# A change to a kernel

A Trainium2 kernel in Tile. Each change is traced through the code before it is run; then its result is given, and at the end why.

## The inputs

From the reference program:

~~~python
kernel_name = 'mk_conv_seq_d2_conv_nchw512_da11cf'
def setup_inputs(seed: int = 0):
    np.random.seed(seed)
    _w = jnp.asarray
    def _rec_inputs():
        import jax
        import jax.numpy as jnp
        _gk = jax.random.key(seed)
        x = -0.0002928 + 1 * jax.random.normal(jax.random.fold_in(_gk, 1), (8, 512, 32, 32), jnp.float32)
        return x
    x = _rec_inputs()
    def _L0_conv_setup():
        import jax, jax.numpy as jnp
        import numpy as np
        import math
        C = 512
        NUM_HEADS = 8
        HEAD_DIM = C // NUM_HEADS
        GROUPS = 8
        EPS = 1e-05
        key = jax.random.key(seed)
        ks = jax.random.split(key, 7)
        B, H, W = (8, 32, 32)
        x = jax.random.normal(ks[0], (B, C, H, W), dtype=jnp.float32)
        gn_scale = jax.random.normal(ks[1], (C,), dtype=jnp.float32) * 0.02 + 1.0
        gn_bias = jax.random.normal(ks[2], (C,), dtype=jnp.float32) * 0.02
        qkv_w = jax.random.normal(ks[3], (3 * C, C), dtype=jnp.float32) / math.sqrt(C)
        qkv_b = jax.random.normal(ks[4], (3 * C,), dtype=jnp.float32) * 0.02
        proj_w = jax.random.normal(ks[5], (C, C), dtype=jnp.float32) / math.sqrt(C)
        proj_b = jax.random.normal(ks[6], (C,), dtype=jnp.float32) * 0.02
        return {'x': x, 'gn_scale': gn_scale, 'gn_bias': gn_bias, 'qkv_w': qkv_w, 'qkv_b': qkv_b, 'proj_w': proj_w, 'proj_b': proj_b}
    _L0_conv_all = _L0_conv_setup()
    _L0_conv_in = {k: v for k, v in _L0_conv_all.items() if k in ('gn_scale', 'gn_bias', 'qkv_w', 'qkv_b', 'proj_w', 'proj_b', )}
    del _L0_conv_all
    def _L1_conv_setup():
        import jax, jax.numpy as jnp
        import numpy as np
        NUM_HEADS = 8
        NUM_GROUPS = 32
        EPS = 1e-05
        key = jax.random.key(seed)
        ks = jax.random.split(key, 7)
        B, C, H, W = (8, 512, 32, 32)
        x = jax.random.normal(ks[0], (B, C, H, W), dtype=jnp.float32)
        gn_w = jnp.ones((C,), dtype=jnp.float32)
        gn_b = jnp.zeros((C,), dtype=jnp.float32)
        qkv_w = jax.random.normal(ks[1], (3 * C, C), dtype=jnp.float32) * (1.0 / np.sqrt(C))
        qkv_b = jnp.zeros((3 * C,), dtype=jnp.float32)
        proj_w = jax.random.normal(ks[2], (C, C), dtype=jnp.float32) * (1.0 / np.sqrt(C))
        proj_b = jnp.zeros((C,), dtype=jnp.float32)
        return {'x': x, 'gn_w': gn_w, 'gn_b': gn_b, 'qkv_w': qkv_w, 'qkv_b': qkv_b, 'proj_w': proj_w, 'proj_b': proj_b}
    _L1_conv_all = _L1_conv_setup()
    _L1_conv_in = {k: v for k, v in _L1_conv_all.items() if k in ('gn_w', 'gn_b', 'qkv_w', 'qkv_b', 'proj_w', 'proj_b', )}
    del _L1_conv_all
    return {
        "x": x,
        "L0_conv_gn_scale": _L0_conv_in["gn_scale"],
        "L0_conv_gn_bias": _L0_conv_in["gn_bias"],
        "L0_conv_qkv_w": _L0_conv_in["qkv_w"],
        "L0_conv_qkv_b": _L0_conv_in["qkv_b"],
        "L0_conv_proj_w": _L0_conv_in["proj_w"],
        "L0_conv_proj_b": _L0_conv_in["proj_b"],
        "L1_conv_gn_w": _L1_conv_in["gn_w"],
        "L1_conv_gn_b": _L1_conv_in["gn_b"],
        "L1_conv_qkv_w": _L1_conv_in["qkv_w"],
        "L1_conv_qkv_b": _L1_conv_in["qkv_b"],
        "L1_conv_proj_w": _L1_conv_in["proj_w"],
        "L1_conv_proj_b": _L1_conv_in["proj_b"],
    }
~~~

## The kernel

This version passes the check below. Parts that the changes do not touch are left out, as marked.

~~~python
import math
from collections import deque
from contextlib import ExitStack
from functools import partial
import concourse.bass as bass
import concourse.tile as tile
from concourse import mybir
from concourse.bass import ts
from concourse.masks import make_identity
F32 = mybir.dt.float32
I32 = mybir.dt.int32
AF = mybir.ActivationFunctionType
ALU = mybir.AluOpType
AX = mybir.AxisListType
DEP = mybir.DependencyInfo(mybir.DependencyClass.Sync, mybir.DependencyReason.DATA)
P = 128
HEADS = 8
EPS = 1e-5
GROUPS = (8, 32)
GAMMA, BETA, QB, KB, VB, PB = range(6)
SUM_MIN, SUM_MAX = 2.0**-20, 2.0**60
def name_of(i):
    return getattr(i, "ins", i).name
def fast_path(ctx, tc, x, qkv_wT, proj_wT, vecs, groups, out, flag):
    nc = tc.nc
    B, C, N = x.shape
    CC = C // P
    D = C // HEADS
    NT = N // P
    FD = 512
    NH = N // FD
    H = P // 2
    FD2 = FD // 2
    BL = 32
    SCALE = 1.0 / math.sqrt(D)
    INNER = {"q": (2, 5, 4, 3), "k": (1, 2, 7, 5, 4, 3), "o": (2, 3, 4)}
    assert D == H and C == FD
    def pool(name, bufs, **kw):
        return ctx.enter_context(tc.tile_pool(name=name, bufs=bufs, **kw))
    const = pool("const", 1)
    wpool = pool("wpool", 1)
    xnpool = pool("xnpool", 1)
    aopool = pool("aopool", 1)
# ... lines 44 to 46 left out
    accpool = pool("accpool", 2)
    tpool = pool("tpool", 1)
    tmppool = pool("tmppool", 1)
    trpool = pool("trpool", 2)
    rbpool = pool("rbpool", 1)
    small = pool("small", 2)
# ... lines 53 to 55 left out
    sbank = [ps.tile([P, 2, FD], F32, tag=f"s{i}", name=f"s{i}") for i in range(2)]
    apair = [ps.tile([P, 2, FD], F32, tag=f"a{i}", name=f"a{i}") for i in range(2)]
    abank = [apair[i // 2][:, i % 2, :] for i in range(4)]
    turns = [t[:, i, :] for i in range(2) for t in (*sbank, *apair)]
    vec = const.tile([P, 2, 6, CC], F32, name="vec")
    gmat = const.tile([P, 2, P], F32, name="gmat")
    ones = const.tile([P, H], F32, name="ones")
    half = const.tile([P, CC], F32, name="half")
    okay = const.tile([P, 2 * BL], F32, name="okay")
    asum = const.tile([P, 2 * B * CC], F32, name="asum")
    inner_left = [
        {
            sel: mids.tile([P, len(ks), 3, P], F32, tag=f"il{sel}{l}", name=f"il{sel}{l}")
# ... lines 69 to 72 left out
    mid = [mids.tile([C, N], F32, tag=f"mid{b}", name=f"mid{b}") for b in range(B)]
    units = [(l, b) for l in range(2) for b in range(B)]
    def gate(*insts):
        n = nc.tensor.nop(nofuse=True)
        n = getattr(n, "ins", n)
        for i in insts:
            tc.add_manual_dep(n, name_of(i), DEP, reason="tiles of the PE run independently")
    def load_x(u, tiles, first=0):
        l, b = units[u]
        src = x[b] if l == 0 else mid[b]
        for c, t in enumerate(tiles, first):
            nc.sync.dma_start(t, src[c * P : (c + 1) * P, :])
    def load_xn(u):
        t = xnpool.tile([P, CC, N], F32, tag="xn", name=f"xn_{u}")
        load_x(u, [t[:, c, :] for c in range(CC)])
        return t
    def load_res(u):
        tiles = [ppool.tile([P, N], F32, tag="p", name=f"x_{u}_{c}") for c in range(CC)]
        load_x(u, tiles)
        return tiles
    def load_weights(l, which=range(3), after=None):
        mats = []
        src = qkv_wT[l].rearrange("(c p) o -> p c o", p=P)
        for i in which:
            a = wpool.tile([P, CC, C], F32, tag=f"w{i}", name=f"w{i}_{l}")
            n = nc.sync.dma_start(a, src[:, :, i * C : (i + 1) * C])
            if after is not None:
                tc.add_manual_dep(
                    getattr(n, "ins", n), name_of(after), DEP, reason="x comes first"
                )
                after = None
            mats.append(a)
        return mats
    def mix_weights(l, mats, engine, first=0):
        lefts, parts = [], []
        add, sub = engine.tensor_add, engine.tensor_sub
        for i, a in enumerate(mats, first):
            a11, a12 = a[:, :2, :FD2], a[:, 2:, :FD2]
            a21, a22 = a[:, :2, FD2:], a[:, 2:, FD2:]
            s1, s2, s4 = (
                wpool.tile([P, 2, FD2], F32, tag=f"s{k}w{i}", name=f"s{k}w{i}_{l}")
                for k in (1, 2, 4)
            )
            parts += [
                partial(add, s1, a21, a22), partial(sub, s2, s1, a11),
                partial(sub, a21, a11, a21), partial(sub, s4, a12, s2),
            ]
            lefts.append({1: a11, 2: a12, 3: s4, 4: a22, 5: s1, 6: s2, 7: a21})
        return lefts, parts
    def mix_right(name, low, high):
        b11, b12 = low[:, :, :FD], low[:, :, FD:]
        b21, b22 = high[:, :, :FD], high[:, :, FD:]
        factors = {1: b11, 2: b21, 3: b22, 7: b12}
        def part(i):
            if i == 0:
                for k, n in ((5, 1), (6, 2), (4, 4)):
                    factors[k] = tpool.tile([P, 2, FD], F32, tag=f"{name[0]}{n}", name=f"{name}_t{n}")
            t1, t2, t4 = (factors[k] for k in (5, 6, 4))
            nc.vector.tensor_sub(
                *((t1, b12, b11), (t2, b22, t1), (t4, b21, t2), (b12, b22, b12))[i]
            )
        return factors, [partial(part, i) for i in range(4)]
    def mix_inner(b, t, engine):
        b11, b12 = b[:, 0, :FD2], b[:, 0, FD2:]
        b21, b22 = b[:, 1, :FD2], b[:, 1, FD2:]
        t1, t2, t3, t4 = (t[:, i, :] for i in range(4))
        sub = engine.tensor_sub
        return {1: b11, 2: b21, 3: b22, 4: t4, 5: t1, 6: t2, 7: t3}, [
            partial(sub, t1, b12, b11), partial(sub, t2, b22, t1),
            partial(sub, t3, b22, b12), partial(sub, t4, b21, t2),
        ]
    def inner_lefts(k, left, made):
        a11, a12 = left[:, 0, :P], left[:, 1, :P]
        a21, a22 = left[:, 0, P:], left[:, 1, P:]
        s1, s2, s4 = made
        return {1: a11, 2: a12, 3: s4, 4: a22, 5: s1, 6: s2, 7: a21}
    def mix_inner_in(b, t, engine):
        sub = engine.tensor_sub
        b11, b12 = b[:, 0, :FD2], b[:, 0, FD2:]
        b21, b22 = b[:, 1, :FD2], b[:, 1, FD2:]
        t1, t2, t4 = (t[:, i, :] for i in range(3))
        sub(t1, b12, b11)
        sub(t2, b22, t1)
        sub(b12, b22, b12)
        sub(t4, b21, t2)
        return {1: b11, 2: b21, 3: b22, 4: t4, 5: t1, 6: t2, 7: b12}
    def mix_inner_left(l, lefts):
        sub = nc.gpsimd.tensor_sub
        def part(sel, n, k, room, after=None):
            left = lefts[sel][k]
            s1, s2, s4 = (room[:, j * P : (j + 1) * P] for j in range(3))
            a11, a12 = left[:, 0, :P], left[:, 1, :P]
            a21, a22 = left[:, 0, P:], left[:, 1, P:]
            first = nc.gpsimd.tensor_add(s1, a21, a22)
            first = getattr(first, "ins", first)
            if after is not None:
                tc.add_manual_dep(first, name_of(after), DEP, reason="spread over attention")
            sub(s2, s1, a11)
            sub(a21, a11, a21)
            sub(s4, a12, s2)
            nc.sync.dma_start(inner_left[l][sel][:, n], room.rearrange("p (s o) -> p s o", s=3))
        return [partial(part, sel, n, k) for sel in lefts for n, k in enumerate(INNER[sel])]
    def left_rooms(name, pool, tag, cols):
        t = pool.tile([P, cols], F32, tag=tag, name=name)
        return [t[:, i : i + 3 * P] for i in range(0, cols - 3 * P + 1, 3 * P)]
    def load_inner_left(u):
        l, _ = units[u]
        flat = vpool.tile([P, NT, C], F32, tag="v", name=f"il_{u}").rearrange("p t o -> p (t o)")
        made, end = {}, 0
        for sel in "qk":
            ks = INNER[sel]
            first, end = end, end + len(ks) * 3 * P
            part = flat[:, first:end].rearrange("p (k s o) -> p k s o", s=3, o=P)
            nc.sync.dma_start(part, inner_left[l][sel])
            made[sel] = {k: [part[:, j, i, :] for i in range(3)] for j, k in enumerate(ks)}
        return made
    def load_proj(l, tag):
        w = wpool.tile([P, CC, C], F32, tag=tag, name=f"wproj_{l}_{tag}")
        nc.sync.dma_start(w, proj_wT[l].rearrange("(c p) o -> p c o", p=P))
        return w
    def norm_parts(u, xs, lo=0, hi=CC):
        l, _ = units[u]
        st = {}
        n = hi - lo
        def work(name):
            return small.tile([P, CC], F32, tag=name, name=f"{name}_{u}_{lo}")[:, :n]
        def stats(c, h):
            if c == lo and h == 0:
                st["stats"] = small.tile([P, CC, NH, 6], F32, tag="stats", name=f"stats_{u}_{lo}")
                st["mv"] = small.tile([P, CC, 2], F32, tag="mv", name=f"mv_{u}_{lo}")[:, :n, :]
            st["last"] = nc.vector.bn_stats(st["stats"][:, c - lo, h, :], xs[:, c, ts(h, FD)])
        def aggregate():
            for c in range(n):
                st["last"] = nc.vector.bn_aggr(
                    st["mv"][:, c, :], st["stats"][:, c, :, :].rearrange("p h s -> p (h s)")
                )
        def grouped(bank, rhs, *after):
            gate(*after)
            for r in range(2):
                rows = slice(r * H, (r + 1) * H)
                nc.tensor.matmul(
                    bank[rows, :n], gmat[rows, l, rows], rhs[rows], start=True, stop=True
                )
        def means(bank, *after):
            grouped(bank, st["mv"][:, :, 0], st["last"], *after)
            mean = st["mean"] = work("mean")
            nc.vector.tensor_copy(mean, bank[:, :n])
            d = work("d")
            nc.vector.tensor_sub(d, st["mv"][:, :, 0], mean)
            d2 = work("d2")
            nc.vector.tensor_mul(d2, d, d)
            e = st["e"] = work("e")
            st["last"] = nc.vector.tensor_add(e, d2, st["mv"][:, :, 1])
        def variances(bank, *after):
            grouped(bank, st["e"], st["last"], *after)
            var = st["var"] = work("var")
            st["last"] = nc.vector.tensor_scalar_add(var, bank[:, :n], EPS)
            y = st["y"] = work("y")
            nc.gpsimd.tensor_tensor(y, var, half[:, :n], ALU.pow)
        def scales():
            y, var = st["y"], st["var"]
# ... lines 234 to 241 left out
            st["scale"] = work("scale")
            nc.vector.tensor_mul(st["scale"], rstd, vec[:, l, GAMMA, lo:hi])
            ms = work("ms")
            nc.vector.tensor_mul(ms, st["mean"], st["scale"])
            st["shift"] = work("shift")
            nc.vector.tensor_sub(st["shift"], vec[:, l, BETA, lo:hi], ms)
        def apply(c, h):
            cols = xs[:, c, ts(h, FD)]
            nc.scalar.activation(
                cols, cols, AF.Identity,
                bias=st["shift"][:, c - lo : c - lo + 1], scale=st["scale"][:, c - lo : c - lo + 1],
            )
        def apply_now(c, h):
            cols = xs[:, c, ts(h, FD)]
            nc.vector.tensor_scalar(
                cols, cols, st["scale"][:, c - lo : c - lo + 1], st["shift"][:, c - lo : c - lo + 1],
                ALU.mult, ALU.add,
            )
        return st, stats, aggregate, means, variances, scales, apply, apply_now
    def norm_first(xs, weights, mixing):
        bank = sbank[1][:, 0, :]
        (
            (first, stats_1, aggregate_1, means_1, variances_1, scales_1, apply_1, apply_now_1),
            (second, stats_2, aggregate_2, means_2, variances_2, scales_2, apply_2, apply_now_2),
        ) = (norm_parts(0, xs, lo, lo + 2) for lo in (0, 2))
        def idle_products(n, of=gmat.rearrange("p l m -> p (l m)")):
            for _ in range(n):
                nc.tensor.matmul(
                    sbank[0][:, 0, : 2 * P], of[:, :P], of[:, : 2 * P], start=True, stop=True
                )
        idle_products(3, xs[:, 0, :])
        for h in range(NH):
            stats_1(0, h)
        mixing_w = weights(first["last"])
        for h in range(NH):
            stats_1(1, h)
        aggregate_1()
        stats_2(2, 0)
        means_1(bank)
        idle_products(3)
        stats_2(2, 1)
        variances_1(bank)
        idle_products(4)
        for h in range(NH):
            stats_2(3, h)
        aggregate_2()
        scales_1()
        apply_now_1(0, 0)
        apply_1(1, 0)
        apply_now_1(0, 1)
        apply_1(1, 1)
        means_2(bank, first["last"])
        idle_products(3)
        mixing_w[0]()
        def rest():
            variances_2(bank)
            mixing[0]()
            scales_2()
            for h in (1, 0):
                apply_now_2(2, h)
                apply_2(3, h)
            mixing[1]()
            mixing_w[1]()
        return rest, mixing_w
    class Unit:
# ... lines 307 to 322 left out
    def blocks(name, left, right, tokens, c11, others, done, u3_in, summed, inner={}, rests=None,
               u2_in=(trpool, "tr"), between=None, behind=None, p1=None):
        bx, by, bz = apair[0], sbank[0], apair[1]
        sums, taken = [], []
        def products(bank, k, start, stop, between=None):
            block_product(bank, left[k], right[k], tokens, start, stop, between)
        def inner_products(bank, k, first=False):
            if k not in inner:
                products(bank, k, first, k != 5)
# ... lines 332 to 340 left out
            }
            def step(j):
                nc.tensor.matmul(
                    dst[j], a[j], b[j], start=j in (1, 5) or first and j in (2, 4),
                    stop=j not in (1, 6), skip_group_check=True,
                )
                if j in to:
                    taken.append(nc.scalar.copy(to[j], dst[j]))
# ... lines 349 to 351 left out
        def fold(rest):
            add = nc.gpsimd.tensor_add
            add(rest[:, 0, FD2:], rest[:, 0, FD2:], rest[:, 1, FD2:])
            add(rest[:, 1, FD2:], rest[:, 1, :FD2], rest[:, 1, FD2:])
        def add_rest(r, h, rest, alone=None):
            if rest is not None:
                fold(rest)
                rests(r, h, rest, alone)
        def work(pool, tag, k):
            sums.append(pool.tile([P, 2, FD], F32, tag=tag, name=f"{k}_{name}"))
            return sums[-1]
# ... lines 363 to 388 left out
        rest = inner_products(bx, 2, fresh)
# ... lines 390 to 404 left out
        rest = inner_products(by, 4)
# ... lines 406 to 410 left out
        rest = inner_products(bz, 3)
# ... lines 412 to 417 left out
    def plain_sum(_, to, bank, more):
        nc.vector.tensor_add(to, bank, more)
    ORDER, ORDER_5, ORDER_1 = (1, 2, 3, 6, 5, 4, 7), (1, 5, 2, 6, 3, 4, 7), (2, 3, 1, 4, 5, 6, 7)
    def room_of(pool, tag):
        return lambda name: pool.tile([P, 2, FD], F32, tag=tag, name=name)
    def inner_of(w, sel, left):
        x, z, s1 = apair[0], apair[1], sbank[1]
# ... lines 425 to 439 left out
    def projections(w, rest, between=None):
        u = w.u
        l, _ = units[u]
        w.last = {"q": [], "k": [], "v": []}
        g = 0
        def done(_):
            nonlocal g
            g += 1
            for part in rest.get(g, ()):
                part()
        early = {"q": {}, "k": {}, "v": {}}
        if between is not None:
            copies = []
            def behind():
                for i, sel, bank, pool, tag in (
                    (1, "k", apair[1], ppool, "p"), (2, "v", sbank[1], rbpool, "rb")
                ):
                    block_product(bank, w.lefts[i][1], w.right[1], sel == "v", True, True)
                    p1 = pool.tile([P, 2, FD], F32, tag=tag, name=f"p1_{sel}_{u}")
                    copies.append(partial(nc.scalar.copy, p1, bank))
                    early[sel]["p1"] = p1
# ... lines 461 to 484 left out
            def summed(r, to, bank, more):
                for i in range(2):
                    pr = 2 * r + i
                    nc.vector.scalar_tensor_tensor(
                        to[:, i, :], bank[:, i, :], vec[:, l, bias, pr : pr + 1], more[:, i, :],
                        ALU.add, ALU.add,
                    )
            def others(r, h, bank, more, part=None):
                for i in range(2):
                    pr = 2 * r + i
                    n = FD if part is None or i == 0 else FD2
                    to, one, two = tiles[pr][:, h * FD : h * FD + n], bank[:, i, :n], more[:, i, :n]
                    w.last[sel].append(
                        nc.vector.tensor_add(to, one, two) if h else
                        nc.vector.scalar_tensor_tensor(
                            to, one, vec[:, l, bias, pr : pr + 1], two, ALU.add, ALU.add
                        )
                    )
            def rests(r, h, rest, alone=None):
                add = nc.gpsimd.tensor_add
                for i in range(2):
                    cols = tiles[2 * r + i][:, ts(h, FD)]
                    if alone is not None and i == 1:
                        add(cols[:, FD2:], alone[:, 1, FD2:], rest[:, 1, FD2:])
                        w.last[sel].append(add(cols[:, :FD2], cols[:, :FD2], rest[:, 1, :FD2]))
                    else:
                        w.last[sel].append(add(cols, cols, rest[:, i, :]))
# ... lines 512 to 518 left out
        def values():
            w.v = vpool.tile([P, NT, C], F32, tag="v", name=f"v_{u}")
            def of_tokens(t):
                return t.rearrange("p a (b o) -> p (a b) o", b=2)
            def v11(bank, more, _):
                to, cols = w.v[:, : NT // 2, :FD2], of_tokens(bank)
                w.last["v"].append(
                    nc.scalar.copy(to, cols) if more is None else
                    nc.vector.tensor_add(to, cols, of_tokens(more))
                )
            def v_others(r, h, bank, more, _=None):
                w.last["v"].append(
                    nc.vector.tensor_add(
                        w.v[:, ts(h, NT // 2), ts(r, FD2)], of_tokens(bank), of_tokens(more)
                    )
                )
# ... lines 535 to 544 left out
        if not w.v_first:
            values()
    def project(w, after):
        l, b = units[w.u]
        dst = mid[b] if l == 0 else out[b]
        g = 0
        def plus(to, o, cols, more):
            return nc.vector.scalar_tensor_tensor(
                to, cols, vec[:, l, PB, o : o + 1], more, ALU.add, ALU.add
            )
        def done(sums):
            nonlocal g
            g += 1
            for i in range(2):
                if g == 2:
                    u2 = sums[1][:, i, :]
                    plus(u2, i, w.res[i][:, FD:], u2)
                elif g == 4:
                    u3 = sums[2][:, i, :]
                    plus(u3, 2 + i, w.res[2 + i][:, FD:], u3)
                elif g == 5:
                    p1 = sums[0][:, i, :]
                    plus(p1, 2 + i, w.res[2 + i][:, :FD], p1)
            after(g)
        results = {}
        def store(o, h):
            nc.sync.dma_start(dst[o * P : (o + 1) * P, ts(h, FD)], results[o, h])
        def c11(bank, *_):
            for i in range(2):
                cols = results[i, 0] = w.res[i][:, :FD]
                plus(cols, i, bank[:, i, :], cols)
        def others(r, h, bank, more, _=None):
            for i in range(2):
                o = 2 * r + i
                results[o, h] = more[:, i, :]
                w.evac[h] = nc.vector.tensor_add(more[:, i, :], bank[:, i, :], more[:, i, :])
                if (r, h) == (1, 1):
                    store(o, h)
        def rests(r, h, rest, _):
            for i in range(2):
                o = 2 * r + i
                cols = results[o, h]
                nc.gpsimd.tensor_add(cols, cols, rest[:, i, :])
                store(o, h)
        w.evac = [None, None]
        x, z, s1 = apair[0], apair[1], sbank[1]
        tmp = room_of(tmppool, "tmp")
        plan = {
            2: (s1, z, ORDER, tmp), 4: (x, s1, ORDER, tmp), 3: (s1, x, ORDER, room_of(accpool, "acc"))
        }
        inner = {k: (*w.inner_o[k], *plan[k]) for k in w.inner_o}
        w.taken = blocks(
            f"o_{w.u}", w.left, w.right_o, False, c11, others, done, (rbpool, "rb"), plain_sum, inner, rests
        )
# ... lines 599 to 601 left out
        def products(g, c):
            o, h = divmod(g, NH)
            nc.tensor.matmul(
                turns[g], w.wproj[:, c, ts(o, P)], w.ao[c // 2][:, c % 2, ts(h, FD)],
                start=(c == 0), stop=(c == CC - 1),
            )
# ... lines 608 to 610 left out
        for part in rest:
# ... lines 612 to 620 left out
    def attention(w, at_step, at_end):
        u = w.u
        w.ao = [
            aopool.tile([P, 2, N], F32, tag=f"ao{i}", name=f"ao_{u}_{i}") for i in range(2)
# ... lines 625 to 627 left out
        state = {"exp": [], "p": [], "free": [[], []], "acc": {}}
        tmps = tmppool.tile([P, 2, FD], F32, tag="tmp", name=f"tmp_{u}")
        def scores(s):
# ... lines 631 to 659 left out
            p = ppool.tile([P, 2, FD], F32, tag="p", name=f"p_{u}_{s}")
# ... lines 661 to 664 left out
        def products(s):
# ... lines 666 to 675 left out
            for r in range(2):
                rows = slice(r * H, (r + 1) * H)
                for j in range(2):
                    lo = pr * P + j * D
                    nc.tensor.matmul(
                        banks[r][j * H : (j + 1) * H, :],
                        w.v[rows, t, lo : lo + D],
                        p[rows, j, :],
                        start=(t == 0),
                        stop=(t == NT - 1),
                    )
        def summed(s, p):
            c, t = divmod(s, NT)
            if t == 0:
                state["first"] = p
                return
            acc = state["acc"].get(c)
            if t == 1:
                acc = accpool.tile([P, 2, FD], F32, tag="acc", name=f"acc_{u}_{c}")
                state["acc"][c] = acc
                nc.vector.tensor_add(acc, state["first"], p)
            else:
                nc.vector.tensor_add(acc, acc, p)
        def evacuate(c):
            pr, qh = divmod(c, NH)
            banks = abank[2 * (c % 2) : 2 * (c % 2) + 2]
            tmp = tmps[:, c % 2, :]
            i0 = nc.scalar.copy(tmp, banks[0])
            i1 = nc.vector.tensor_add(w.ao[pr // 2][:, pr % 2, ts(qh, FD)], banks[1], tmp)
            state["free"][c % 2] = [i0, i1]
        def transposed(c):
            tr = trpool.tile([P, 2, FD], F32, tag="tr", name=f"tr_{u}_{c}")
            nc.vector.transpose(tr, state["acc"].pop(c))
            state["tr"] = tr
        def reduced(c):
            pr, qh = divmod(c, NH)
            if qh == 0:
                state["red"] = small.tile([P, 2, NH, FD // BL], F32, tag="red", name=f"red_{u}_{pr}")
            red = state["red"]
            nc.vector.tensor_reduce(
                red[:, :, qh, :], state["tr"].rearrange("p j (f i) -> p j f i", i=BL), AX.X, ALU.add
            )
            if qh == NH - 1:
                lt = small.tile([BL, P // BL - 1, 2 * BL], F32, tag="lt", name=f"lt_{u}_{pr}")
                for k in range(1, P // BL):
                    nc.sync.dma_start(
                        lt[:, k - 1, :], red[k * BL : (k + 1) * BL].rearrange("i j h f -> i (j h f)")
                    )
                state["lt"] = lt
        def reciprocals(pr):
            def work(name):
                return small.tile([BL, 2 * BL], F32, tag=name, name=f"{name}_{u}_{pr}", bufs=1)
            lt = state["lt"]
            one, two, tot, rows, rec = map(work, ("one", "two", "tot", "rows", "rec"))
            nc.vector.tensor_add(
                one, state["red"][:BL].rearrange("i j h f -> i (j h f)"), lt[:, 0, :]
            )
            nc.vector.tensor_add(two, lt[:, 1, :], lt[:, 2, :])
            nc.vector.tensor_add(tot, one, two)
            nc.vector.transpose(rows, tot)
# ... lines 736 to 739 left out
            drec = dram.tile([2, N], F32, tag="drec", name=f"drec_{u}_{pr}")
            nc.sync.dma_start(
                drec.rearrange("j (p i) -> p j i", i=BL), rec.rearrange("p (j i) -> p j i", i=BL)
            )
            rb = rbpool.tile([P, N], F32, tag="rb", name=f"rb_{u}_{pr}")
            for j in range(2):
                nc.sync.dma_start(
                    rb[j * H : (j + 1) * H, :], drec[j : j + 1, :].to_broadcast([H, N])
                )
            state["rb"] = rb
        def divide(pr):
            col = u * CC + pr
            nc.vector.scalar_tensor_tensor(
                w.ao[pr // 2][:, pr % 2, :], w.ao[pr // 2][:, pr % 2, :], 1.0, state["rb"], ALU.mult, ALU.mult,
                accum_out=asum[:, col : col + 1],
            )
        def add_bias(pr, h):
            cols = w.ao[pr // 2][:, pr % 2, ts(h, FD)]
            nc.scalar.activation(
                cols, cols, AF.Identity, bias=vec[:, units[u][0], VB, pr : pr + 1]
            )
        follow = {s: [s - 1] for s in range(NT, n_steps)}
        follow.update({s: [s - 2] for s in range(2, NT - 1)})
        follow[NT - 1] = [NT - 3, NT - 2]
        follow[n_steps - 2] = []
        follow[n_steps - 1] = [n_steps - 3, n_steps - 2]
        for s in range(n_steps):
            c, t = divmod(s, NT)
            p = scores(s)
            for done in follow.get(s, ()):
                products(done)
            if t == 0 and c > 0:
                evacuate(c - 1)
                transposed(c - 1)
            if t == 2 and c > 0:
                reduced(c - 1)
            if c % NH == 1 and t == 0 and c > 1:
                reciprocals(c // NH - 1)
            if c % NH == 1 and t == 6 and c > 1:
                divide(c // NH - 1)
            if c % NH == 0 and t in (2, 3) and c > 2:
                add_bias(c // NH - 2, t - 2)
            summed(s, p)
            at_step(s, state)
        products(n_steps - 1)
        at_end()
# ... lines 786 to 790 left out
        def bias_last():
            for h in range(NH):
                add_bias(CC - 1, h)
        w.right_o, mixing = mix_right(f"o_{u}", *w.ao)
        parts = {
            3: [lambda: reciprocals(CC - 1)], 10: [lambda: divide(CC - 1)], 14: [bias_last],
            17: mixing[:2], 21: [mixing[3], mixing[2]],
        }
        w.inner_o = {}
        l, _ = units[u]
        src = inner_left[l]["o"].rearrange("p k s o -> p (k s) o")
        lefts = []
        def load_left():
            n = 2 * FD // P
            t = trpool.tile([P, n, P], F32, tag="tr", name=f"lo_{u}")
            nc.sync.dma_start(t, src[:, :n, :])
            lefts.extend(t[:, i, :] for i in range(n))
        def mix_o(k):
            tag = {2: "x2", 3: "x1", 4: "x4"}[k]
            room = tpool.tile([P, 4, FD2], F32, tag=tag, name=f"ro{k}_{u}")
            if k == INNER["o"][-1]:
                w.inner_o[k] = mix_inner_in(w.right_o[k], room, nc.vector)
                lefts.append(room[:, 3, :P])
                nc.sync.dma_start(lefts[-1], src[:, len(lefts) - 1, :])
            else:
                w.inner_o[k], subs = mix_inner(w.right_o[k], room, nc.vector)
                for part in subs:
                    part()
        def finish():
            for i, k in enumerate(INNER["o"]):
                w.inner_o[k] = (inner_lefts(k, w.left[k], lefts[3 * i : 3 * i + 3]), w.inner_o[k])
        parts[15] = [load_left]
        parts[18] = [partial(mix_o, 2)]
        parts[21] += [partial(mix_o, 4), partial(mix_o, 3)]
        w.finish = finish
        return parts
    xn = xnpool.tile([P, CC, N], F32, tag="xn", name="xn_0")
    tiles = [xn[:, c, :] for c in range(CC)]
    load_x(0, tiles[:2])
    nc.sync.dma_start(gmat, groups.rearrange("l p m -> p l m"))
    load_x(0, tiles[2:], 2)
    nc.sync.dma_start(vec, vecs.rearrange("p (l v c) -> p l v c", l=2, v=6))
    nc.vector.memset(ones, 1.0)
    nc.vector.memset(half, -0.5)
    nc.vector.memset(okay, 1.0)
    right, mixing = mix_right("x_0", xn[:, :2], xn[:, 2:])
    lefts, left_o, mixing_o = [], {}, []
    def first_weights(after):
        made, parts = mix_weights(0, load_weights(0, after=after), nc.vector)
        lefts.extend(made)
        (made,), parts_o = mix_weights(0, [load_proj(0, "wproj")], nc.vector, 3)
        left_o.update(made)
        mixing_o.extend(parts_o)
        return parts
    between, mixing_w = norm_first(xn, first_weights, mixing)
    rest = {g: mixing_w[i : i + 2] for i, g in ((2, 1), (8, 3), (10, 5), (4, 8), (6, 10))}
    rest[12] = mixing_o
    old = None
    for u in range(2 * B):
        w = Unit()
        w.u, w.right, w.lefts, w.inner = u, right, lefts, None
        w.evac_before, w.taken_before = [], []
        rest.setdefault(2, []).extend([mixing[3], mixing[2]])
        for sel in "qk":
            tiles = [
                qkpool.tile([P, N], F32, tag=sel, name=f"{sel}_{u}_{pr}") for pr in range(CC)
            ]
            setattr(w, sel, tiles)
        if u > 0:
            w.made, w.inner, parts = old.made_next, {}, {}
            for k in INNER["q"]:
                room = ppool.tile([P, 4, FD2], F32, tag="p", name=f"r{k}_{u}")
                w.inner[k], parts[k] = mix_inner(right[k], room, nc.gpsimd)
            for k, pr in ((1, 3), (7, 2)):
                room = w.k[pr].rearrange("p (a b) -> p a b", a=4)
                w.inner[k], parts[k] = mix_inner(right[k], room, nc.vector)
            for part in parts[2] + parts[5]:
                part()
            for g, k in ((2, 4), (3, 3), (5, 1), (7, 7)):
                rest.setdefault(g, []).extend(parts[k])
        if u == B - 1:
            coming, made_parts = [], []
            def mix_coming(lo, hi):
                for part in coming[1][lo:hi]:
                    part()
            def first_made():
                made_parts.extend(mix_inner_left(1, dict(zip("qk", coming[0]))))
                for room in left_rooms("lt", trpool, "tr", 2 * FD):
                    made_parts.pop(0)(room)
            rest[14].append(lambda: coming.extend(mix_weights(1, load_weights(1, (0, 1)), nc.vector)))
            for g, lo, hi in ((15, 0, 4), (17, 4, 6), (20, 6, 8)):
                rest.setdefault(g, []).append(partial(mix_coming, lo, hi))
            rest[20].append(first_made)
        if u == 0:
            def first_left_part(i, part):
                part(left_rooms(f"l{i}", tpool, ("o1", "o2", "o4")[i % 3], 2 * FD)[0])
            after = [14] * len(INNER["q"]) + [
                14 + {1: 1, 2: 3, 7: 4, 5: 5, 4: 6, 3: 7}[k] for k in INNER["k"]
            ]
            for i, part in enumerate(mix_inner_left(0, dict(zip("qk", lefts)))):
                rest.setdefault(after[i], []).append(partial(first_left_part, i, part))
        projections(w, rest, between)
        between = None
        if old is not None:
            old.res = load_res(old.u)
        nxt = None
        if u + 1 < 2 * B:
            xn = load_xn(u + 1)
            nxt = norm_parts(u + 1, xn)
            right, mixing = mix_right(f"x_{u + 1}", xn[:, :2], xn[:, 2:])
        else:
            again = load_xn(u)
            w.res = [again[:, c, :] for c in range(CC)]
            w.wproj = load_proj(1, "w0")
        left_parts = []
        if u == B - 1:
            lefts = coming[0]
            rooms = left_rooms("lw2", wpool, "w2", CC * C)
            for k in (1, 2, 4):
                rooms += left_rooms(f"ls{k}", wpool, f"s{k}w2", 2 * FD2)
            made_parts = [
                partial(part, rooms[i % len(rooms)]) for i, part in enumerate(made_parts)
            ]
        def stats_of(*which):
            for i in which if nxt is not None else ():
                nxt[1](i // NH, i % NH)
        if old is not None:
            old.left = left_o
            old.finish()
            stats_after = {3: (0, 1, 2), 4: (3,), 6: (4, 5), 7: (6, 7)}
            def after(g):
                stats_of(*stats_after.get(g, ()))
                if u == B - 1:
                    for part in {3: made_parts[:3], 7: made_parts[3:]}.get(g, ()):
                        part()
            project(old, after)
            if u == B - 1:
                left_v, mixing_w = mix_weights(1, load_weights(1, (2,)), nc.vector, 2)
                lefts = lefts + left_v
                left_parts = [
                    lambda _, i=i: [part() for part in mixing_w[i : i + 2]] for i in (0, 2)
                ]
            w.evac_before, w.taken_before = old.evac, old.taken
            if u == B:
                (left_o,), mixing_o = mix_weights(1, [load_proj(1, "wproj")], nc.vector, 3)
                left_parts = [
                    lambda _, i=i: [part() for part in mixing_o[i : i + 2]] for i in (0, 2)
                ]
        if u % B == 0:
            left_parts = left_parts + [
                lambda step, i=i, part=part: part(
                    left_rooms(f"lo{i}_{u}", tpool, f"o{i}", 2 * FD)[0], step
                )
                for i, part in zip(
                    (1, 2, 4), mix_inner_left(units[u][0], {"o": left_o})
                )
            ]
        def at_step(s, state):
            if nxt is None:
                return
            st, stats, aggregate, means, variances, scales, apply, _ = nxt
            c, t = divmod(s, NT)
            if left_parts and t in (3, 7) and s >= 3 * NT - 1:
                left_parts.pop(0)(state["exp"][-1])
            pair = (c + 1) % 2
            free = state["free"][pair]
            late = int(u == 0)
            if late and NT // 2 <= s < 2 * NT and s % 3 != 2:
                stats_of((s - NT // 2) * 2 // 3)
            if c == 1 + late and t == 1:
                aggregate()
            elif c == 1 + late and t == 3:
                means(abank[2 * pair], *free)
                free[:] = [st["last"]]
            elif c == 1 + late and t == 5:
                variances(abank[2 * pair], *free)
                free[:] = [st["last"]]
            elif c == 2 + late and t == 0:
                scales()
            elif late and 3 <= c < 6 and t in (3, 5, 7):
                i = 3 * (c - 3) + (t - 3) // 2
                if i < CC * NH:
                    apply(i // NH, i % NH)
            elif not late and 2 <= c < 2 + CC and t in (4, 6):
                apply(c - 2, int(t == 6))
            elif c == 2 + CC and t in (2, 5):
                mixing[int(t == 5)]()
        def at_end():
            if u + 1 < 2 * B:
                w.made_next = load_inner_left(u + 1)
        rest = attention(w, at_step, at_end)
        old = w
    both = const.tile([P, 1], F32, name="both")
    def verdict():
        fin = small.tile([P, 2 * B * CC], F32, tag="fin", name="fin", bufs=1)
        nc.vector.tensor_scalar(fin, asum, 0.0, 0.0, ALU.mult, ALU.is_equal)
        low = small.tile([P, 2], F32, tag="low", name="low", bufs=1)
        nc.vector.tensor_reduce(low[:, 0:1], fin, AX.X, ALU.min)
        nc.vector.tensor_reduce(low[:, 1:2], okay, AX.X, ALU.min)
        nc.vector.tensor_mul(both, low[:, 0:1], low[:, 1:2])
    project_last(old, [part for g in (3, 10, 14) for part in rest[g]] + [verdict])
    nc.tensor.matmul(turns[0][:1, :1], both, ones[:, :1], start=True, stop=True)
    nc.scalar.copy(flag, turns[0][:1, :1])
def general_path(ctx, tc, x, qkv_wT, proj_wT, vecs, groups, out):
    nc = tc.nc
    B, C, N = x.shape
    CC = C // P
    D = C // HEADS
    NT = N // P
    FD = 512
    NH = N // FD
    QC = 256
    KT = FD // P
    SCALE = 1.0 / math.sqrt(D)
    def pool(name, bufs, **kw):
        return ctx.enter_context(tc.tile_pool(name="g" + name, bufs=bufs, **kw))
# ... lines 1007 to 1009 left out
    aopool = pool("aopool", CC)
    vpool = pool("vpool", NT)
    qkpool = pool("qkpool", 1)
    ppool = pool("ppool", 2)
# ... lines 1014 to 1017 left out
    def bank(name):
        return ps_1.tile([P, FD], F32, tag="bank", name="g" + name)
    vec = const.tile([P, 2, 6, CC], F32, name="gvec")
    nc.sync.dma_start(vec, vecs.rearrange("p (l v c) -> p l v c", l=2, v=6))
    gmat = const.tile([P, 2, P], F32, name="ggmat")
    nc.sync.dma_start(gmat, groups.rearrange("l p m -> p l m"))
    wqkv, wproj = [], []
    for l in range(2):
        w = const.tile([P, CC, 3 * C], F32, name=f"gwqkv_{l}")
        nc.sync.dma_start(w, qkv_wT[l].rearrange("(c p) o -> p c o", p=P))
        wqkv.append(w)
        w = const.tile([P, CC, C], F32, name=f"gwproj_{l}")
        nc.sync.dma_start(w, proj_wT[l].rearrange("(c p) o -> p c o", p=P))
        wproj.append(w)
    ident = const.tile([P, P], F32, name="gident")
    make_identity(nc, ident)
    def group_norm(l, xs):
        def work(name, *shape):
            return small.tile([P, *(shape or (CC,))], F32, tag=name, name=f"g{name}_{l}")
# ... lines 1037 to 1059 left out
        nc.vector.reciprocal(r0, s0)
        s1 = work("s1")
        nc.vector.tensor_mul(s1, var, r0)
        s2 = work("s2")
        nc.vector.tensor_add(s2, s1, s0)
        s3 = work("s3")
        nc.vector.tensor_scalar_mul(s3, s2, 0.5)
        rstd = work("rstd")
        nc.vector.reciprocal(rstd, s3)
# ... lines 1069 to 1075 left out
        for c in range(CC):
            t = xnpool.tile([P, N], F32, tag="xn", name=f"gxn_{l}_{c}")
# ... lines 1078 to 1082 left out
    def layer(l, b, xs):
        xn = group_norm(l, xs)
        vT = []
        for t in range(NT):
# ... lines 1087 to 1092 left out
            v = vpool.tile([P, C], F32, tag="v", name=f"gv_{l}_{t}")
# ... lines 1094 to 1096 left out
        for pr in range(CC):
            q = qkpool.tile([P, N], F32, tag="q", name=f"gq_{l}_{pr}")
            k = qkpool.tile([P, N], F32, tag="k", name=f"gk_{l}_{pr}")
            ao = aopool.tile([P, N], F32, tag="ao", name=f"gao_{l}_{pr}")
# ... lines 1101 to 1119 left out
            for chunk in range(N // QC):
                pav = bank(f"pav_{l}_{pr}_{chunk}")
                for j in range(2):
                    rows = slice(j * D, (j + 1) * D)
                    pts = ptpool.tile([P, NT, QC], F32, tag="pts", name=f"gpts_{l}_{pr}_{chunk}_{j}")
                    for col in range(QC // P):
                        i = chunk * (QC // P) + col
                        name = f"{l}_{pr}_{i}_{j}"
                        s = ps_s.tile([P, N], F32, tag="s", name=f"gs_{name}")
# ... lines 1129 to 1133 left out
                        nmax = small.tile([P, 1], F32, tag="nmax", name=f"gnmax_{name}")
                        nc.vector.tensor_reduce(nmax, s, AX.X, ALU.max, negate=True)
                        p = ppool.tile([P, N], F32, tag="p", name=f"gp_{name}")
                        sums = small.tile([P, 1], F32, tag="sums", name=f"gsums_{name}")
                        nc.scalar.activation(p, s, AF.Exp, bias=nmax, accum_out=sums)
                        rsum = small.tile([P, 1], F32, tag="rsum", name=f"grsum_{name}")
# ... lines 1140 to 1170 left out
    with tc.For_i(0, B, 1) as b:
        xs = []
        for c in range(CC):
            t = xpool.tile([P, N], F32, tag="x", name=f"gx_{c}")
# ... lines 1175 to 1182 left out
def attention_blocks_kernel(tc, x, qkv_wT, proj_wT, vecs, groups, out):
    nc = tc.nc
    with tc.tile_pool(name="flag", bufs=1) as keep:
        flag = keep.tile([1, 1], I32, name="flag")
        with ExitStack() as ctx:
            ctx.enter_context(tc.manual_schedule())
            fast_path(ctx, tc, x, qkv_wT, proj_wT, vecs, groups, out, flag)
        good = nc.values_load(flag[0:1, 0:1], min_val=0, max_val=P)
        with tc.If(good < P, preferred_fallthrough_block=False):
            with ExitStack() as ctx:
                general_path(ctx, tc, x, qkv_wT, proj_wT, vecs, groups, out)
def kernel(**inputs):
# ... lines 1195 to 1198 left out
    B, C, H, W = given["x"].shape
# ... lines 1200 to 1222 left out
    aps = {
        name: nc.dram_tensor(name, a.shape, mybir.dt.from_np(a.dtype), kind="ExternalInput").ap()
        for name, a in arrays.items()
    }
    out = nc.dram_tensor("out_dram", (B, C, H * W), F32, kind="ExternalOutput").ap()
# ... lines 1228 to 1240 left out
~~~

## The check

Each version is built for the chip and then run in the instruction-level simulator with its race detector on. The run must end, and the outputs must be finite and agree with the reference within bounds. A version can fail by a data race, a semaphore race, a deadlock, NaN or inf, wrong values, a read of memory that it has not written, or a refusal by the build. The simulator fills memory that was never written with NaN and refuses most reads of bytes that still belong to an earlier tile. Tile gives a tile its slot at its first write; tiles of one tag take their slots in the order in which the code first writes them, while other ready work may be reordered; a deadlock over slots is found when the kernel is built.

## Change 1, to the kernel above

~~~diff
--- before.py
+++ after.py
@@ -158,19 +158,22 @@
         return {1: b11, 2: b21, 3: b22, 4: t4, 5: t1, 6: t2, 7: b12}
     def mix_inner_left(l, lefts):
         sub = nc.gpsimd.tensor_sub
-        def part(sel, n, k, room, after=None):
+        def part(sel, n, k, room, later=None):
             left = lefts[sel][k]
             s1, s2, s4 = (room[:, j * P : (j + 1) * P] for j in range(3))
             a11, a12 = left[:, 0, :P], left[:, 1, :P]
             a21, a22 = left[:, 0, P:], left[:, 1, P:]
-            first = nc.gpsimd.tensor_add(s1, a21, a22)
-            first = getattr(first, "ins", first)
-            if after is not None:
-                tc.add_manual_dep(first, name_of(after), DEP, reason="spread over attention")
+            nc.gpsimd.tensor_add(s1, a21, a22)
             sub(s2, s1, a11)
             sub(a21, a11, a21)
             sub(s4, a12, s2)
-            nc.sync.dma_start(inner_left[l][sel][:, n], room.rearrange("p (s o) -> p s o", s=3))
+            out = partial(
+                nc.sync.dma_start, inner_left[l][sel][:, n], room.rearrange("p (s o) -> p s o", s=3)
+            )
+            if later is None:
+                out()
+            else:
+                later.append(out)
         return [partial(part, sel, n, k) for sel in lefts for n, k in enumerate(INNER[sel])]
     def left_rooms(name, pool, tag, cols):
         t = pool.tile([P, cols], F32, tag=tag, name=name)
@@ -810,8 +813,9 @@
             room = tpool.tile([P, 4, FD2], F32, tag=tag, name=f"ro{k}_{u}")
             if k == INNER["o"][-1]:
                 w.inner_o[k] = mix_inner_in(w.right_o[k], room, nc.vector)
-                lefts.append(room[:, 3, :P])
-                nc.sync.dma_start(lefts[-1], src[:, len(lefts) - 1, :])
+                if u != B:
+                    lefts.append(room[:, 3, :P])
+                    nc.sync.dma_start(lefts[-1], src[:, len(lefts) - 1, :])
             else:
                 w.inner_o[k], subs = mix_inner(w.right_o[k], room, nc.vector)
                 for part in subs:
@@ -819,7 +823,17 @@
         def finish():
             for i, k in enumerate(INNER["o"]):
                 w.inner_o[k] = (inner_lefts(k, w.left[k], lefts[3 * i : 3 * i + 3]), w.inner_o[k])
-        parts[15] = [load_left]
+        def make_left():
+            rooms = [
+                r for i in range(2) for r in left_rooms(f"lo{i}_{u}", trpool, "tr", 2 * FD)
+            ]
+            for room, part in zip(rooms, mix_inner_left(l, {"o": left_o})):
+                part(room, behind_loads)
+                lefts.extend(room[:, j * P : (j + 1) * P] for j in range(3))
+        if u == B:
+            parts[20] = [make_left]
+        else:
+            parts[15] = [load_left]
         parts[18] = [partial(mix_o, 2)]
         parts[21] += [partial(mix_o, 4), partial(mix_o, 3)]
         w.finish = finish
@@ -845,7 +859,7 @@
     between, mixing_w = norm_first(xn, first_weights, mixing)
     rest = {g: mixing_w[i : i + 2] for i, g in ((2, 1), (8, 3), (10, 5), (4, 8), (6, 10))}
     rest[12] = mixing_o
-    old = None
+    old, behind_loads = None, []
     for u in range(2 * B):
         w = Unit()
         w.u, w.right, w.lefts, w.inner = u, right, lefts, None
@@ -868,6 +882,9 @@
                 part()
             for g, k in ((2, 4), (3, 3), (5, 1), (7, 7)):
                 rest.setdefault(g, []).extend(parts[k])
+        if u == B + 1:
+            for g, part in zip((9, 10, 12, 13), mixing_o):
+                rest.setdefault(g, []).append(part)
         if u == B - 1:
             coming, made_parts = [], []
             def mix_coming(lo, hi):
@@ -876,16 +893,21 @@
             def first_made():
                 made_parts.extend(mix_inner_left(1, dict(zip("qk", coming[0]))))
                 for room in left_rooms("lt", trpool, "tr", 2 * FD):
-                    made_parts.pop(0)(room)
+                    made_parts.pop(0)(room, behind_loads)
             rest[14].append(lambda: coming.extend(mix_weights(1, load_weights(1, (0, 1)), nc.vector)))
             for g, lo, hi in ((15, 0, 4), (17, 4, 6), (20, 6, 8)):
                 rest.setdefault(g, []).append(partial(mix_coming, lo, hi))
             rest[20].append(first_made)
         if u == 0:
             def first_left_part(i, part):
-                part(left_rooms(f"l{i}", tpool, ("o1", "o2", "o4")[i % 3], 2 * FD)[0])
+                tag = ("o1", "o2", "o4")[i % 3]
+                part(left_rooms(f"l{i}", tpool, tag, 2 * FD)[0])
             after = [14] * len(INNER["q"]) + [
                 14 + {1: 1, 2: 3, 7: 4, 5: 5, 4: 6, 3: 7}[k] for k in INNER["k"]
+            ]
+            rest[13] = [
+                partial(first_left_part, i, part)
+                for i, part in enumerate(mix_inner_left(0, {"o": left_o}))
             ]
             for i, part in enumerate(mix_inner_left(0, dict(zip("qk", lefts)))):
                 rest.setdefault(after[i], []).append(partial(first_left_part, i, part))
@@ -898,6 +920,9 @@
             xn = load_xn(u + 1)
             nxt = norm_parts(u + 1, xn)
             right, mixing = mix_right(f"x_{u + 1}", xn[:, :2], xn[:, 2:])
+            for transfer in behind_loads:
+                transfer()
+            behind_loads.clear()
         else:
             again = load_xn(u)
             w.res = [again[:, c, :] for c in range(CC)]
@@ -928,30 +953,18 @@
                 left_v, mixing_w = mix_weights(1, load_weights(1, (2,)), nc.vector, 2)
                 lefts = lefts + left_v
                 left_parts = [
-                    lambda _, i=i: [part() for part in mixing_w[i : i + 2]] for i in (0, 2)
+                    lambda i=i: [part() for part in mixing_w[i : i + 2]] for i in (0, 2)
                 ]
             w.evac_before, w.taken_before = old.evac, old.taken
             if u == B:
                 (left_o,), mixing_o = mix_weights(1, [load_proj(1, "wproj")], nc.vector, 3)
-                left_parts = [
-                    lambda _, i=i: [part() for part in mixing_o[i : i + 2]] for i in (0, 2)
-                ]
-        if u % B == 0:
-            left_parts = left_parts + [
-                lambda step, i=i, part=part: part(
-                    left_rooms(f"lo{i}_{u}", tpool, f"o{i}", 2 * FD)[0], step
-                )
-                for i, part in zip(
-                    (1, 2, 4), mix_inner_left(units[u][0], {"o": left_o})
-                )
-            ]
         def at_step(s, state):
             if nxt is None:
                 return
             st, stats, aggregate, means, variances, scales, apply, _ = nxt
             c, t = divmod(s, NT)
             if left_parts and t in (3, 7) and s >= 3 * NT - 1:
-                left_parts.pop(0)(state["exp"][-1])
+                left_parts.pop(0)()
             pair = (c + 1) % 2
             free = state["free"][pair]
             late = int(u == 0)
~~~

### Trace

1. The diff in order.
 - `mix_inner_left.part`: `after` becomes `later`. The manual dependency goes, and the store to `inner_left[l][sel][:, n]` is issued at once or appended to a list.
 - `mix_o`: for `u == B` the ninth left and its DMA are skipped.
 - `make_left`: new. It takes two `trpool` "tr" tiles, runs at `parts[20]` when `u == B`, and replaces `load_left` there.
 - `behind_loads`: a new list, flushed after `load_xn(u + 1)`.
 - `u == B + 1`: the four `mixing_o` parts go to groups 9, 10, 12, 13.
 - `first_made`: its two stores are deferred.
 - `u == 0`: `rest[13]` makes the "o" parts in `tpool` o1/o2/o4.
 - `left_parts`: the "o" entries and the `mixing_o` entries are removed, and the remaining lambdas take no argument.

2. Names and call shapes. `part(sel, n, k)` is a partial, so `part(room, behind_loads)` binds `room` and `later`. The later `partial(part, rooms[...])` is called as `part()`, giving `later=None` and an immediate store. `out` inside `part` is local to it, so `project`, which uses `out[b]`, still sees the kernel argument. `behind_loads` is a local of `fast_path`, bound before the unit loop and only mutated after that. `left_parts.pop(0)()` meets only `lambda i=i`, because the other two producers, which took one argument, are removed. The calls agree.

3. Unit 0, group 13: are the "o" lefts ready? `left_o.update(made)` runs in `first_weights`, called from `norm_first`, before the loop. `rest[12] = mixing_o` runs all four outer additions first; group 13 follows. The inner parts then write `sub(a21, a11, a21)` in place in left[2], left[3], left[4], which are a12, s4 and a22. The outer `add(s1, a21, a22)` and `sub(s4, a12, s2)` read a22 and a12, but at group 12, before this change. The tracked read-before-write between VectorE and GpSimd carries that order.

4. Rooms of group 13. i = 0, 1, 2 gives o1, o2, o4, each 1024 columns, of which `[0]` is columns 0..383. Group 14 then takes the same tags for q with bufs 1, so q's first write to o1 waits for the "o" store from o1. That store is issued at once on sync and depends only on the GpSimd writes ahead of it. No wait points back. The tile names l0, l1, l2 are repeated. Would the build object? The tile API lets a loop reuse one variable name as the default tag, and slots go by tag; the printed lines show no uniqueness check.

5. Does layer 0 mix its lefts only once? The old `if u % B == 0` block is gone, so `a21` is changed once, at group 13. `load_left` for unit 0 runs in iteration 1 at group 15 and reads `inner_left[0]["o"]`, stored in iteration 0. It has been written by then.

6. Iteration 7 (`u == B - 1`). `first_made` at group 20 takes "lt" in tag "tr", two rooms (0 and 384). Their stores wait in the list until after `load_res(6)` and `load_xn(8)`. Could sync stall for ever there? `load_xn(8)` waits for readers of xn_7, which are projections already written. The next printed "tr" writer after that is `transposed(0)` in attention, later in the code than the flush. `project` takes "rb" for u2. Nothing ahead of the stores needs the "lt" slot, so there is no cycle. The remaining eight parts meet rooms 5 + 3 = 8, as before. `load_inner_left(8)` comes at `at_end` of iteration 7, after all ten q and k stores.

7. Iteration 8 (`u == B`). `project(old)` still uses layer 0's `left_o`, since `old.left = left_o` precedes the reassignment. Then wproj for layer 1 is loaded and `mixing_o` is replaced; its parts do not run in this attention. Does anything read the mixed proj weights before iteration 9? The next `old.left = left_o` use is `project` of unit 8, in iteration 9 after `projections`. Groups 9, 10, 12, 13 have run by then. `rest[10]` already holds `divide`, and the part is appended after it.

8. `make_left`, iteration 9, group 20. `l` is `units[8][0]` = 1. `left_o` is read late through the closure and is layer 1's. Two "tr" tiles give 2 + 2 rooms; `zip` with three parts uses rooms 0, 1, 2. Parts follow `INNER["o"]` = (2, 3, 4), each appending s1, s2, s4, so `lefts` has nine views. `finish` slices `lefts[3*i : 3*i+3]` in the same order. `mix_o(4)` at group 21 skips its append, so no tenth entry appears.

9. Are two "tr" slots available at group 20? Lines of `blocks` and `projections` that place u2 are left out. By the printed default, u2 uses "tr". In iteration 7 of the passing code, one slot is held by `load_left` from group 15 through `project`, while "lt" takes a slot at group 20, so whatever v's u2 does, that slot comes free without the other. In iteration 9 there is no `load_left`; lo0 can have the slot it held, and lo1 the one "lt" took. If u2 has a reader in group 21 it is a VectorE addition, and lo1's GpSimd write merely waits for it. No further "tr" request is printed before attention.

10. Life of lo0 and lo1. Readers are PE in `project(8)` and the flush after `load_xn(10)`; 9 + 1 < 16, so the flush branch is taken. Both precede `transposed` of iteration 9. The three stores fill columns n = 0, 1, 2 of `inner_left[1]["o"]`. Iteration 10's `load_left` at group 15 reads eight of the nine blocks and `mix_o(4)` the ninth; all nine were stored in iteration 9. The in-place a21 of layer 1 is changed once.

11. Removed wait. The `add_manual_dep` on `state["exp"][-1]` carried the reason "spread over attention"; it ordered no buffer that the parts use, and data dependencies remain from the tiles. Engine legality: only VectorE and GpSimd SBUF add/sub and sync DMAs between SBUF and DRAM are moved, with no PSUM operand, which the Trainium skill forbids to GpSimd and DMA. SBUF space does not grow, since "tr", o1, o2, o4 keep their sizes.

12. Weighing. No buffer is read before its writer and no value is mixed twice. The riskiest new access is the pair of "tr" tiles held from group 20 through `project` and the flush; `u2_in` being "rb" in `project`, and the flush standing before attention's `transposed`, close it on the printed lines. What remains is a slot wait inside the unseen lines of `blocks`, which would show as a deadlock at build. The forecast is a pass.

Verdict before the run: it passes the check (chance of passing: 84 in 100).

### Result

The version deadlocked.

~~~text
DeadlockException: Deadlock detected!
Tile u2_o_8_13955 (needed by I-13956, InstTensorTensor from kernel.py::422) is waiting for a slot of tag 'tr' of pool 'trpool' (bufs=2); all of that tag's slots are held by lo0_8_13894, lo1_8_13895.
If the tiles on a line above must be live at the same time, raise bufs= for their tag or give some of them another tag.
  line 1241, in kernel: with tile.TileContext(nc) as tc:
~~~

## Trying a fix

The message says u2_o_8 needs a "tr" slot while lo0_8 and lo1_8 hold both. `project` passes `(rbpool, "rb")` as the eighth argument of `blocks`, which is `u3_in`; `u2_in` keeps its default `(trpool, "tr")`. `make_left` takes two "tr" tiles whose views are left factors of that same `project`, so likely both are still needed when u2_o_8 is first written. The line with `for i in range(2)` in `make_left` set it off. With u2 left in "tr", a repair must leave one slot free. One tile holds 1024 / 128 = 8 of the nine blocks, and the old code kept the ninth in `room[:, 3, :P]` of tag "x4". Restoring that placement needs no new space. The third part then runs once that room exists, with s4 placed apart. No other printed place holds two.

~~~diff
--- before.py
+++ after.py
@@ -159,7 +159,8 @@
     def mix_inner_left(l, lefts):
         sub = nc.gpsimd.tensor_sub
-        def part(sel, n, k, room, later=None):
+        def part(sel, n, k, room, later=None, last=None):
             left = lefts[sel][k]
-            s1, s2, s4 = (room[:, j * P : (j + 1) * P] for j in range(3))
+            s1, s2 = room[:, :P], room[:, P : 2 * P]
+            s4 = room[:, 2 * P : 3 * P] if last is None else last
             a11, a12 = left[:, 0, :P], left[:, 1, :P]
             a21, a22 = left[:, 0, P:], left[:, 1, P:]
@@ -168,11 +169,19 @@
             sub(a21, a11, a21)
             sub(s4, a12, s2)
-            out = partial(
-                nc.sync.dma_start, inner_left[l][sel][:, n], room.rearrange("p (s o) -> p s o", s=3)
-            )
+            if last is None:
+                outs = [partial(
+                    nc.sync.dma_start, inner_left[l][sel][:, n], room.rearrange("p (s o) -> p s o", s=3)
+                )]
+            else:
+                outs = [
+                    partial(nc.sync.dma_start, inner_left[l][sel][:, n, 0, :], s1),
+                    partial(nc.sync.dma_start, inner_left[l][sel][:, n, 1, :], s2),
+                    partial(nc.sync.dma_start, inner_left[l][sel][:, n, 2, :], s4),
+                ]
             if later is None:
-                out()
+                for out in outs:
+                    out()
             else:
-                later.append(out)
+                later.extend(outs)
         return [partial(part, sel, n, k) for sel in lefts for n, k in enumerate(INNER[sel])]
     def left_rooms(name, pool, tag, cols):
@@ -803,5 +812,5 @@
         l, _ = units[u]
         src = inner_left[l]["o"].rearrange("p k s o -> p (k s) o")
-        lefts = []
+        lefts, left_tail = [], []
         def load_left():
             n = 2 * FD // P
@@ -814,6 +823,8 @@
             if k == INNER["o"][-1]:
                 w.inner_o[k] = mix_inner_in(w.right_o[k], room, nc.vector)
-                if u != B:
-                    lefts.append(room[:, 3, :P])
+                lefts.append(room[:, 3, :P])
+                if u == B:
+                    left_tail.pop()(lefts[-1])
+                else:
                     nc.sync.dma_start(lefts[-1], src[:, len(lefts) - 1, :])
             else:
@@ -825,10 +836,10 @@
                 w.inner_o[k] = (inner_lefts(k, w.left[k], lefts[3 * i : 3 * i + 3]), w.inner_o[k])
         def make_left():
-            rooms = [
-                r for i in range(2) for r in left_rooms(f"lo{i}_{u}", trpool, "tr", 2 * FD)
-            ]
-            for room, part in zip(rooms, mix_inner_left(l, {"o": left_o})):
-                part(room, behind_loads)
-                lefts.extend(room[:, j * P : (j + 1) * P] for j in range(3))
+            t = trpool.tile([P, 2 * FD], F32, tag="tr", name=f"lo_{u}")
+            lefts.extend(t[:, j * P : (j + 1) * P] for j in range(2 * FD // P))
+            made = mix_inner_left(l, {"o": left_o})
+            for i in range(2):
+                made[i](t[:, 3 * i * P : 3 * (i + 1) * P], behind_loads)
+            left_tail.append(partial(made[2], t[:, 6 * P :], behind_loads))
         if u == B:
             parts[20] = [make_left]
~~~

One "tr" tile now lives from group 20 through `project(8)`, so u2_o_8 has the other slot, as it has beside `load_left` in other iterations. The nine views keep the order that `finish` slices. New risks are the GpSimd write of s4 into the "x4" room, which waits for that room as the old DMA did, and five stores in place of three. A race or wrong values further on, hidden by the build failure, remain possible but less likely than a pass. Chance of passing: 83 in 100.

The patched version passed the check.

The pass confirms that one "tr" tile beside u2_o_8 suffices, with the ninth left in the "x4" room; the patched version was not run on a chip. The patch cures the fault: it keeps the change and moves only the third part, from group 20 to 21, with three stores for that part in place of one. "No other printed place holds two" is too wide: in iteration 7 `load_left` and "lt" overlap, but "lt" is free once its stores end. The order inside `blocks` was a guess at left-out lines, marked likely.

## Why change 1 failed

The rule that decides the case comes from the text on the check, the message and the printed pool: a tile gets its slot at its first write, and with `bufs=2` a third tile of the tag waits until the last use of an earlier one, read or write, is done. If the last reader of every tile that holds a slot must come behind the waiting write, the wait cannot end. Before the change, `load_left` took a single "tr" tile for eight lefts, which left the other slot for u2 throughout `project`.

On a chip. The build stops while the instructions are being ordered, so no program exists and nothing reaches a chip.

The trace in hindsight. Step 6 went wrong first: "`project` takes "rb" for u2". Its sentence just before, that the next printed "tr" writer after the flush is `transposed(0)`, is false for the same reason: u2 in `project` comes earlier. Step 12 repeated it as "`u2_in` being "rb" in `project`". The position of the argument was not counted against the printed signature.

Step 9 therefore claimed falsely "No further "tr" request is printed before attention". It had even noted that "by the printed default, u2 uses "tr"", but applied this only to `projections`. Step 10 had the other half: both tiles are read by PE in `project(8)`. Two held slots, two buffers and one more request in the same call point to the failure from printed lines, though the order inside `blocks` is left out.

Step 9's comparison with "lt" also missed a difference. Once GpSimd has filled it, "lt" is read by its stores alone, issued before `project`, so it could free its slot, while `lo1` stays in use until its product. Step 12 placed the remaining risk in unseen lines, though the signature and the call were printed.

To carry over. When a change keeps more tiles of a tag live, or keeps them live longer, match each call that runs while they live to its signature, defaults included, and count the tiles of the tag that must be live at once against `bufs`.
